# A change to a kernel

A Trainium2 kernel in raw Bass. Each change is traced through the code before it is run; then its result is given, and at the end why.

## The inputs

The reference program's inputs, by name, type and shape:

~~~text
x: float32 [32, 100, 512]
ctx_512: float32 [32, 361, 128]
L0_attn_wq: float32 [512, 16, 128]
L0_attn_wk: float32 [512, 16, 128]
L0_attn_wv: float32 [512, 16, 128]
L0_attn_wo: float32 [16, 128, 512]
L0_attn_q_scale: float32 [128]
L0_attn_k_scale: float32 [128]
L0_xattn_Wq: float32 [512, 512]
L0_xattn_Wkv_expand: float32 [1024, 128]
L0_xattn_Wout: float32 [512, 512]
L0_ffn_Wg: float32 [1408, 512]
L0_ffn_Wu: float32 [1408, 512]
L0_ffn_Wd: float32 [512, 1408]
L0_ffn_Wr: float32 [8, 512]
L0_ffn_Ag: float32 [8, 16, 512]
L0_ffn_Bg: float32 [8, 1408, 16]
L0_ffn_Au: float32 [8, 16, 512]
L0_ffn_Bu: float32 [8, 1408, 16]
L0_ffn_Ad: float32 [8, 16, 1408]
L0_ffn_Bd: float32 [8, 512, 16]
~~~

## The kernel

This version passes the check below. Parts that the changes do not touch are left out, as marked.

~~~python
from contextlib import ExitStack
import numpy as np
import concourse.bass as bass
from concourse import mybir
ALU = mybir.AluOpType
ACT = mybir.ActivationFunctionType
AX = mybir.AxisListType
F32 = mybir.dt.float32
F16 = mybir.dt.float16
BF16 = mybir.dt.bfloat16
P = 128
S = 100
E = 512
KC = E // P
H = 16
D = 128
HG = 4
NHG = H // HG
GB = 5
TILES = 25
# ... lines 21 to 23 left out
ROWS = 112
# ... lines 25 to 29 left out
FC = F // P
NE = 8
R = 16
L = 128
CD = E // H
# ... lines 35 to 37 left out
MEM = 53208
def tiles_of(nb):
    n = -(-nb * S // P)
    assert nb * S % n == 0
    return n, nb * S // n
# ... lines 43 to 58 left out
def decoder_layer(nc, x, wq, wk, wv, wo, q_scale, k_scale, ctxT_in, cwq, cwkv_in, cwo, wg, wu, wd,
                  ag, au, ad, bg, bu, bd, wr, x1, out):
    NB = x.shape[0] // S
    FULL, REST = NB // GB, NB % GB
    NT, TM = tiles_of(GB)
    GS = GB * S
    STEPS, ALL = NHG * NB, NHG * TILES
    assert NB * S == TILES * P and NB == 32
    with ExitStack() as ctx:
# ... lines 68 to 72 left out
        class Cut:
            def __init__(self, at):
                self.at = at
            def __call__(self, shape, dt=F32):
                n = int(np.prod(shape))
                words = n if dt == F32 else (n + 1) // 2
                ap = mem[:, self.at:self.at + words]
                self.at += words
                assert self.at <= MEM, self.at
                if dt != F32:
                    ap = ap.bitcast(dt)
                names = "abcd"[:len(shape)]
                sizes = {k: v for k, v in zip(names, shape)}
                return ap.rearrange(f"p ({' '.join(names)}) -> p {' '.join(names)}", **sizes)
        cut = Cut(0)
        ident = cut([P])
        ident16 = cut([P], BF16)
        mask = cut([HG, S], BF16)
# ... lines 91 to 105 left out
        cut = Cut(w0_at)
# ... lines 107 to 110 left out
        ag_hi, ag_lo = cut([KC, P], F16), cut([KC, P], F16)
        au_hi, au_lo = cut([KC, P], F16), cut([KC, P], F16)
# ... lines 113 to 123 left out
        cut = Cut(stages_at)
# ... lines 125 to 131 left out
        assert cut.at <= w1_at
        cut = Cut(w1_at)
# ... lines 134 to 139 left out
        shared_end = cut.at
        coT_hi, coT_lo = cut([KC, GS], F16), cut([KC, GS], F16)
        nrm = Cut(cut.at)([NT, E])
# ... lines 143 to 153 stand in the diff
        spread = Cut(cut.at)([NT, 4, NE, R])
        gb = cut([GS])
        ub = cut([GS])
# ... lines 157 to 160 left out
        tmp = cut([4, GS])
        cut = Cut(a_rest)
        xr = cut([3, E])
        probs = cut([HG, S])
        assert cut.at <= hb_at
        cut = Cut(hb_at)
        stage_b = Cut(cut.at)([2, 2048])
        cut = Cut(cut.at + -cut.at % 8)
        pT = cut([2, 2 * HG, ROWS], F16)
        p_split = cut([2, 2, HG, D], F16)
        assert cut.at <= hb_at + 2048
        cut = Cut(hb_at + 2048)
        xin = cut([3, E])
        cut = Cut(hb_at + 4096)
        cut = Cut(cut.at + -cut.at % 8)
# ... lines 176 to 191 left out
        mx = cut([HG])
        den = cut([HG])
        rden = cut([HG])
        ps = ctx.enter_context(nc.psum_tensor("ps", [P, 8, 512], F32))
        ps_v, ps_s, ps_w, ps_o = (ps[:, b, :] for b in range(4, 8))
        names = ("ident0 ident half scales qks wld0 wld1 whi wlo xin0 xin1 xin2 bst mv var rstd xn lnT xhi "
                 "xlo qp kp sqq sqk ss ms rr qf khi klo qhi qlo qkT0 qkT1 vp ve vb0 vb1 s mx sub exp den rden "
# ... lines 199 to 205 stand in the diff
        block = ctx.enter_context(nc.Block())
        FIRST_STEP = projected_step(0) - 4
        def turned_tile(n):
# ... lines 209 to 251 left out
        def fills_b(n):
            return sum(slot_b(k) == slot_b(n) for k in range(n + 1))
        def before_b(n):
            return max([k for k in range(n) if slot_b(k) == slot_b(n)], default=-1)
        def b_pieces_split(n):
            return [k for k, at in enumerate(B_SPLIT) if at == n]
        def b_pieces_loaded(n):
            return [k for k, at in enumerate(B_SPLIT) if at - 1 == n]
        def over_groups(eng, group):
            with eng.Fori(0, FULL - 1) as g:
                group(g, GB, GB)
            group(FULL - 1, GB, REST)
            if REST:
# ... lines 265 to 278 stand in the diff
            return [t for t in range(nt) if -(-(t + 1) * tm // S) <= nb - 1]
        w_src = [w.rearrange("(c p) n -> p c n", p=P) for w in (wq, wk, wv)]
        wo_src = wo.rearrange("(h d) n -> d h n", d=D)
# ... lines 282 to 285 left out
        def piece(k, hi):
# ... lines 287 to 291 left out
        B_PIECES = []
# ... lines 293 to 321 left out
        def beside_first(b):
            return range(len(B_PIECES))[B_IN_A + 2 * b:B_IN_A + 2 * b + 2]
        LINKS = 18
        @block.sync
        def _(sp):
# ... lines 327 to 337 left out
            def load_piece_b(n):
                src, chunks, width, _ = B_PIECES[n]
# ... lines 340 to 423 left out
            def layer(g, nb, nxt):
                nt, tm = tiles_of(nb)
                t0 = sp.snap(g * GS) if nxt == GB else g * GS
                b0 = sp.snap(g * GB) if nxt == GB else g * GB
                if nxt:
                    ahead, keys = rows_of(x1[GS:, :], t0, nxt), keys_of(b0, nxt, GB)
                    sp.wait_ge(c["v"], g * GB + nb)
                    load_keys(keys, nxt)
                    sp.wait_ge(c["moved"], g + 1)
                    sp.wait_ge(c["yn"], g * 2 * NT + 2 * nt)
                    load_rows(yn, ahead, nxt, "yn_in")
                    sp.wait_ge(c["lnT"], (g + 1) * 2 * NT + tiles_of(nxt)[0])
                    load_rows(yn, ahead, nxt, "y")
                sp.wait_ge(c["add"], g * NT + nt)
                b0 = sp.snap(g * GB) if nxt == GB else g * GB
                sp.dma_start(rows_of(out, b0 * S, nb), y[0:tm, 0:nt, :]).then_inc(c["out"], 16)
# ... lines 440 to 448 left out
        def _(pool):
# ... lines 450 to 452 left out
            pool.affine_select(out=ident[:, :], in_=ident[:, :], compare_op=ALU.not_equal, fill=1.0,
                               base=0, pattern=[[-1, P]], channel_multiplier=1).then_inc(s["ident"], 1)
# ... lines 455 to 459 left out
            pool.affine_select(out=ident16[:, :], in_=ident16[:, :], compare_op=ALU.not_equal,
                               fill=1.0, base=0, pattern=[[-1, P]],
                               channel_multiplier=1).then_inc(c["mask"], 1)
            pool.affine_select(out=mask[0:S, :, :], in_=mask[0:S, :, :], compare_op=ALU.is_ge,
                               fill=-1e30, base=0, pattern=[[0, HG], [-1, S]],
                               channel_multiplier=1).then_inc(c["mask"], 1)
# ... lines 466 to 473 left out
            def norm(n):
                pool.wait_ge(s["rden"], n + 1)
                pool.tensor_tensor(probs[0:S, :, :], probs[0:S, :, :],
                                   rden[0:S, :].unsqueeze(2).to_broadcast([S, HG, S]),
                                   ALU.mult).then_inc(s["norm"], 1)
            def probs_lo(n):
                pool.wait_ge(s["phi"], n + 1)
                pool.tensor_tensor(p_split[0:S, n % 2, 1, :, 0:S], probs[0:S, :, :],
                                   p_split[0:S, n % 2, 0, :, 0:S], ALU.subtract).then_inc(s["plo"], 1)
# ... lines 483 to 500 left out
            def layer(g, nb, nxt):
                gs = nb * S
                for j in range(FC):
                    for i in range(3):
                        if i == 0:
                            pool.wait_ge(c["sg0"], g * FC + j + 1)
                            pool.wait_ge(c["ub"], g * FC + j + 1)
                        else:
                            pool.wait_ge(c["sgs"], g * 2 * FC + 2 * j + i)
                            pool.wait_ge(c["us"], g * 2 * FC + 2 * j + i)
                        if j:
                            pool.wait_ge(c["hlo"], g * 3 * FC + 3 * (j - 1) + i + 1)
                        pool.tensor_tensor(hh[:, i, 0:gs], gate[:, i, 0:gs],
                                           ub[:, 0:gs] if i == 0 else up[:, i - 1, 0:gs],
                                           ALU.mult).then_inc(c["h"], 1)
                    if nxt and j == LN_STATS_CHUNK:
                        nt, tm = tiles_of(nxt)
                        power(0, nt, tm, (g + 1) * (NT + 1) + 1)
                if nxt:
# ... lines 520 to 531 stand in the diff
                    pool.wait_ge(c["out"], g * 16)
                pool.wait_ge(c["x2"], g * NT + nt)
                pool.tensor_tensor(y[0:tm, 0:nt, :], yn[0:tm, 0:nt, :],
# ... lines 535 to 541 stand in the diff
                act.wait_ge(s[f"wld{k % 2}"], 16 * (k // 2 + 1))
                if k >= 8:
                    act.wait_ge(s["w"], TILES * (k // 4 - 1))
                act.activation(piece(k, True), stages[:, k % 2, :, :], ACT.Copy,
                               scale=W_SCALE).then_inc(s["whi"], 1)
            def split_b_hi(n):
# ... lines 548 to 551 left out
                elif n == 6:
# ... lines 553 to 559 left out
                elif n == 15:
                    act.wait_ge(s["vp"], ALL)
                    act.wait_ge(s["kp"], ALL)
                else:
                    act.wait_ge(s["w"], ALL)
# ... lines 565 to 570 left out
            def rows_hi(u):
                act.wait_ge(s["lnT"], u + 1)
                act.activation(xT_hi[:, :, u * P:(u + 1) * P],
                               bank("rows", u).rearrange("p (c t) -> p c t", c=KC),
                               ACT.Copy).then_inc(s["xhi"], 1)
# ... lines 576 to 610 left out
            def take_o_hi(n):
# ... lines 612 to 619 left out
                op.then_inc(s["ohi"], 1)
# ... lines 621 to 639 left out
            def row_hi(count, t, tm, bank):
                act.wait_ge(c["lnT"], count + t + 1)
                act.activation(yT_hi[:, :, t * tm:(t + 1) * tm],
                               ps[:, bank, 0:KC * tm].rearrange("p (c t) -> p c t", c=KC),
                               ACT.Copy).then_inc(c["lnhi"], 1)
            def cross_attention(g, nb, last_nb):
# ... lines 646 to 649 left out
                for b in range(nb):
                    act.wait_ge(c["v"], g * GB + b + 1)
                    act.activation(cv[0:S, b, :], ps[0:S, 2 + b % 2, :], ACT.Copy,
                                   scale=CV_SCALE).then_inc(c["ve"], 1)
                if last_nb:
                    act.wait_ge(c["dsum"], g)
                    act.activation(d_hi[:, 0:last_nb * S], tmp[:, 0, 0:last_nb * S],
                                   ACT.Copy).then_inc(c["dhi"], 1)
                for m in range(KC):
                    act.wait_ge(c["qp"], g * KC + m + 1)
# ... lines 660 to 687 stand in the diff
                nt, tm = tiles_of(nb)
                gs = nb * S
                act.wait_ge(c["top"], g + 1)
                act.activation(rt["p"][0:tm, 0:nt, :], rt["p"][0:tm, 0:nt, :],
                               ACT.Exp).then_inc(c["rexp"], 1)
                for k in range(4):
                    act.wait_ge(c["mT"], g * 4 + k + 1)
                    act.activation(msk[:, k, 0:gs], ps[:, 2 + k % 2, 0:gs],
                                   ACT.Copy).then_inc(c["mTe"], 1)
                for i in range(4):
                    act.wait_ge(c["am"], g * 4 + i + 1)
                    act.activation(am_hi[:, i, 0:gs], tmp[:, i, 0:gs], ACT.Copy).then_inc(c["ahi"], 1)
                def half_h(i, jj):
# ... lines 701 to 703 left out
                    act.activation(hb_hi[:, jj, 0:gs] if i == 0 else hs_hi[:, i - 1, 0:gs],
                                   hh[:, i, 0:gs], ACT.Copy).then_inc(c["hhi"], 1)
                for j in range(FC):
                    act.wait_ge(c["base"], g * 2 * FC + 2 * j + 1)
                    if j:
                        act.wait_ge(c["gs"], g * 2 * FC + 2 * j)
                    act.activation(gb[:, 0:gs], ps[:, 0, 0:gs], ACT.Copy).then_inc(c["gb"], 1)
# ... lines 711 to 717 left out
                    act.wait_ge(c["base"], g * 2 * FC + 2 * j + 2)
# ... lines 719 to 731 left out
                else:
                    act.wait_ge(c["dsum"], g + 1)
                    act.activation(d_hi[:, 0:gs], tmp[:, 0, 0:gs], ACT.Copy).then_inc(c["dhi"], 1)
# ... lines 735 to 737 left out
        def _(dve):
# ... lines 739 to 743 left out
            def split_b_lo(n):
                _, _, _, parts = B_PIECES[n]
                dve.wait_ge(c["whi"], n + 1)
                for hi, lo, a, b in parts:
                    src = stage_b[:, slot_b(n), a:b]
                    if len(hi.shape) == 3:
                        src = src.rearrange("p (c n) -> p c n", c=hi.shape[1])
                    op = dve.scalar_tensor_tensor(out=lo, in0=src, scalar=W_SCALE, in1=hi,
                                                  op0=ALU.mult, op1=ALU.subtract)
                op.then_inc(c["wlo"], 1)
# ... lines 754 to 805 left out
            def subtract_max(n):
                sc = ps_s[0:S, 0:HG * S].rearrange("p (h t) -> p h t", h=HG)
                dve.wait_ge(s["s"], n + 1)
                dve.tensor_reduce(mx[0:S, :], sc, AX.X, ALU.max).then_inc(s["mx"], 1)
# ... lines 810 to 862 left out
            def row_lo(count, t, tm, bank):
                dve.wait_ge(c["lnhi"], count + t + 1)
                dve.tensor_tensor(yT_lo[:, :, t * tm:(t + 1) * tm],
                                  ps[:, bank, 0:KC * tm].rearrange("p (c t) -> p c t", c=KC),
                                  yT_hi[:, :, t * tm:(t + 1) * tm], ALU.subtract).then_inc(c["lnlo"], 1)
# ... lines 868 to 875 left out
            for n in range(FIRST_STEP, STEPS + 3):
# ... lines 877 to 887 left out
                if n == -4:
                    dve.wait_ge(s["scales"], 32)
                    dve.tensor_tensor(qks[:, :], qf[:, 0, :], qf[:, 1, :],
                                      ALU.mult).then_inc(s["qks"], 1)
# ... lines 892 to 906 left out
                for k in b_pieces_split(n):
                    split_b_lo(k)
                for u in projected_at(n):
                    sum_squares(u, 0)
                if n == B_STATS:
                    first_stats(0, GB)
                if n == B_NORM:
                    first_rows(0, GB)
            def add_out(g, t, tm):
# ... lines 916 to 922 stand in the diff
                dve.wait_ge(c["ad"], g * FC + FC)
                for i in range(2):
                    dve.scalar_tensor_tensor(out=tmp[:, i, 0:gs], in0=ps[:, 6 + i, 0:gs],
                                             scalar=LORA / W_SCALE, in1=msk[:, 2 + i, 0:gs],
                                             op0=ALU.mult, op1=ALU.mult).then_inc(c["dt"], 1)
                dve.wait_ge(c["dt"], g * 2 + 2)
                dve.tensor_tensor(tmp[:, 0, 0:gs], tmp[:, 0, 0:gs], tmp[:, 1, 0:gs],
                                  ALU.add).then_inc(c["dsum"], 1)
                dve.wait_ge(c["dhi"], g + 1)
                dve.tensor_tensor(d_lo[:, 0:gs], tmp[:, 0, 0:gs], d_hi[:, 0:gs],
                                  ALU.subtract).then_inc(c["dlo"], 1)
            def cross_attention(g, nb, last_nb):
                nt, tm = tiles_of(nb)
                gs = nb * S
                for t in range(min(nt, 2)):
                    row_lo(g * 2 * NT, t, tm, t)
                for m in range(KC):
                    dve.wait_ge(c["ck"], g * KC + m + 1)
                    dve.tensor_copy(ckT[:, m, 0:gs], ps[:, 2 + m, 0:gs]).then_inc(c["cke"], 1)
                for t in range(2, nt):
# ... lines 943 to 972 stand in the diff
                                             scalar=1 / (CV_SCALE * W_SCALE), in1=yn[0:tm, t, :],
                                             op0=ALU.mult, op1=ALU.add).then_inc(c["x2"], 1)
                    dve.wait_ge(c["x2"], g * NT + t + 1)
# ... lines 976 to 1016 stand in the diff
                dve.wait_ge(c["rl"], g + 1)
                chain = [g * LINKS]
                def link(ins):
# ... lines 1020 to 1022 left out
                def wide(name):
                    return col[name][0:tm, 0:nt].unsqueeze(2).to_broadcast([tm, nt, NE])
                dve.wait_ge(c["rank"], NE)
                lg, p, a, z = (rt[n][0:tm, 0:nt, :] for n in "lpab")
                link(dve.tensor_scalar(lg, ps[0:tm, 6, 0:nt * NE].rearrange("p (t e) -> p t e", e=NE),
                                       1 / (X_SCALE * W_SCALE), None, ALU.mult))
                link(dve.tensor_reduce(col["m"][0:tm, 0:nt], lg, AX.X, ALU.max))
                dve.tensor_tensor(p, lg, wide("m"), ALU.subtract).then_inc(c["top"], 1)
# ... lines 1031 to 1034 left out
                for k, w in enumerate(("w1", "w2")):
# ... lines 1036 to 1039 left out
                    link(dve.tensor_tensor(sel[k][0:tm, 0:nt, :], a, wide("m"), ALU.is_equal))
                    link(dve.tensor_tensor(sel[2 + k][0:tm, 0:nt, :], sel[k][0:tm, 0:nt, :], wide(w),
                                           ALU.mult))
                    if k == 0:
                        link(dve.scalar_tensor_tensor(out=p, in0=sel[0][0:tm, 0:nt, :], scalar=-2.0,
                                                      in1=p, op0=ALU.mult, op1=ALU.add))
                for k in range(4):
                    dve.tensor_copy(spread[0:tm, 0:nt, k, :, :],
                                    sel[k][0:tm, 0:nt, :].unsqueeze(3).to_broadcast([tm, nt, NE, R])
                                    ).then_inc(c["spread"], 1)
                for i in range(4):
# ... lines 1051 to 1057 stand in the diff
                for i in range(4):
                    dve.wait_ge(c["ahi"], g * 4 + i + 1)
                    dve.tensor_tensor(am_lo[:, i, 0:gs], tmp[:, i, 0:gs], am_hi[:, i, 0:gs],
                                      ALU.subtract).then_inc(c["alo"], 1)
                def lo_h(i, j):
# ... lines 1063 to 1065 left out
                    dve.tensor_tensor(lo, hh[:, i, 0:gs], hi, ALU.subtract).then_inc(c["hlo"], 1)
                for j in range(FC):
# ... lines 1068 to 1070 left out
                    for i in (1, 2):
# ... lines 1072 to 1075 left out
                        dve.tensor_tensor(gate[:, i, 0:gs], ps[:, 2 * i, 0:gs], gb[:, 0:gs],
                                          ALU.add).then_inc(c["gs"], 1)
                        dve.wait_ge(c["ub"], g * FC + j + 1)
                        dve.scalar_tensor_tensor(out=up[:, i - 1, 0:gs], in0=ps[:, 2 * i + 1, 0:gs],
                                                 scalar=H_SCALE / (X_SCALE * W_SCALE),
                                                 in1=ub[:, 0:gs], op0=ALU.mult,
                                                 op1=ALU.add).then_inc(c["us"], 1)
# ... lines 1083 to 1099 left out
        def _(pe):
            pe.wait_ge(s["ident"], 1)
            def three(out_ap, pairs):
                mm = None
                for i, (ah, al, bh, bl) in enumerate(pairs):
                    pe.matmul(out_ap, ah, bh, start=(i == 0), stop=False)
                    pe.matmul(out_ap, ah, bl, start=False, stop=False)
                    mm = pe.matmul(out_ap, al, bh, start=False, stop=(i == len(pairs) - 1))
# ... lines 1108 to 1112 left out
            def turn_rows(u):
                pe.wait_ge(s["xn"], u + 1)
                bank_free("rows", u)
                for e in range(KC):
                    mm = pe.transpose(bank("rows", u)[:, e * P:(e + 1) * P], xin[:, u % 3, e * P:(e + 1) * P],
# ... lines 1118 to 1130 left out
            def scores(n):
                hg, b = divmod(n, NB)
                u, first = hg * TILES + (b * S + S - 1) // P, hg * TILES + b * S // P
                at = first % SLOTS * P + b * S % P
                for k in (u - 1, u):
                    if k >= 0:
                        pe.wait_ge(s[f"qkT{k % 2}"], turned(k))
                if n:
                    pe.wait_ge(s["sub"], n)
                for h in range(HG):
                    q_hi, q_lo, k_hi, k_lo = (qkT[:, i * HG + h, at:at + S] for i in range(4))
                    mm = three(ps_s[0:S, h * S:(h + 1) * S], [(q_hi, q_lo, k_hi, k_lo)])
                mm.then_inc(s["s"], 1)
# ... lines 1144 to 1154 left out
            def mix_values(n):
# ... lines 1156 to 1161 left out
                if n:
                    pe.wait_ge(s["olo"], n)
                for h in range(HG):
                    a, b = h * D, (h + 1) * D
                    mm = three(ps_o[:, h * S:(h + 1) * S],
                               [(v[0:S, n % 3, 0, a:b], v[0:S, n % 3, 1, a:b],
                                 pT[0:S, n % 2, h, 0:S], pT[0:S, n % 2, HG + h, 0:S])])
                mm.then_inc(s["o"], 1)
            def project_wo(w):
# ... lines 1171 to 1173 left out
                pe.wait_ge(s["olo"], hg * NB + (t * P + P - 1) // S + 1)
                if w:
                    pe.wait_ge(s["add"], w)
# ... lines 1177 to 1192 left out
            pe.wait_ge(s["add"], ALL)
            pe.wait_ge(c["wlo"], B_FIRST)
            pe.wait_ge(c["wkv"], 16)
            pe.wait_ge(c["mask"], 5)
            def turn_row(count, src, t, tm, bank):
                pe.wait_ge(c["yn"], count + t + 1)
                for e in range(KC):
                    mm = pe.transpose(ps[:, bank, e * tm:(e + 1) * tm],
                                      src[0:tm, t, e * P:(e + 1) * P], ident[0:tm, 0:tm])
                mm.then_inc(c["lnT"], 1)
            def chunks(w):
                return [w[:, e, :] for e in range(KC)]
            def wide(out_ap, w_hi, w_lo, a, b, gs):
                return three(out_ap, [(w_hi[e][:, a:b], w_lo[e][:, a:b],
                                       yT_hi[:, e, 0:gs], yT_lo[:, e, 0:gs]) for e in range(KC)])
            def project_out(g, piece, tm):
# ... lines 1209 to 1223 stand in the diff
                pe.wait_ge(c["hlo"], g * 3 * FC + 3 * j + 3)
                for i in range(2):
                    pe.matmul(ps[:, 6 + i, 0:gs], ad_hi[:, j, :], hs_hi[:, i, 0:gs],
# ... lines 1227 to 1229 left out
                    mm = pe.matmul(ps[:, 6 + i, 0:gs], ad_lo[:, j, :], hs_hi[:, i, 0:gs],
                                   start=False, stop=(j == FC - 1))
                mm.then_inc(c["ad"], 1)
            def cross_attention(g, nb, last_nb):
                nt, tm = tiles_of(nb)
                gs = nb * S
                made = [0]
                def some_out(n):
                    for _ in range(n if last_nb else 0):
                        project_out(g - 1, made[0], tiles_of(last_nb)[1])
                        made[0] += 1
# ... lines 1241 to 1250 left out
                for m in range(KC):
                    pe.matmul(ps[:, 2 + m, 0:gs], cwkv[:, m * P:(m + 1) * P], ctxT[:, 0:gs],
                              start=True, stop=True).then_inc(c["ck"], 1)
                if last_nb:
                    down_factors(g - 1, last_nb * S, FC - 1)
                for t in range(2, nt):
                    pe.wait_ge(c["lnlo"], g * 2 * NT + t - 1)
                    turn_row(g * 2 * NT, yn, t, tm, t % 2)
                for b in range(nb):
                    if b < 2:
                        pe.wait_ge(c["cke"], g * KC + b + 1)
                    else:
                        pe.wait_ge(c["ve"], g * GB + b - 1)
                    pe.matmul(ps[0:S, 2 + b % 2, :], ctxT[:, b * S:(b + 1) * S], cwkv[:, E:2 * E],
                              start=True, stop=True).then_inc(c["v"], 1)
                pe.wait_ge(c["lnlo"], g * 2 * NT + nt)
                for m in range(KC):
                    if m == 2:
# ... lines 1269 to 1347 stand in the diff
                for k in range(4):
                    pe.wait_ge(c["spread"], g * 4 + k + 1)
                    if k >= 2:
                        pe.wait_ge(c["mTe"], g * 4 + k - 1)
                    for t in range(nt):
                        mm = pe.transpose(ps[:, 2 + k % 2, t * tm:(t + 1) * tm],
                                          spread[0:tm, t, k, :, :].rearrange("p e r -> p (e r)"),
                                          ident[0:tm, 0:tm])
                    mm.then_inc(c["mT"], 1)
                for j in range(FC):
# ... lines 1358 to 1361 left out
                    wide(ps[:, 0, 0:gs], wg_hi, wg_lo, f0, f1, gs).then_inc(c["base"], 1)
                    if j:
                        pe.wait_ge(c["ub"], g * FC + j)
                    wide(ps[:, 1, 0:gs], wu_hi, wu_lo, f0, f1, gs).then_inc(c["base"], 1)
# ... lines 1366 to 1426 left out
~~~

## The check

Each version is built for the chip and then run in the instruction-level simulator with its race detector on. The run must end, and the outputs must be finite and agree with the reference within bounds. A version can fail by a data race, a semaphore race, a deadlock, NaN or inf, wrong values, a read of memory that it has not written, or a refusal by the build. The simulator fills memory that was never written with NaN and refuses most reads of bytes that still belong to an earlier tile.

## Change 1, to the kernel above

~~~diff
--- before.py
+++ after.py
@@ -143,11 +143,14 @@
         qpT = cut([KC, GS])
         ckT = cut([KC, GS])
         cv = cut([GB, E])
-        cprobs = cut([4, HG, S])
         cpT = cut([4, HG, S])
-        cmx = cut([4, HG])
-        cden = cut([4, HG])
-        crden = cut([4, HG])
+        co, cden_r = cut([KC, S]), cut([KC, S])
+        mxT = cut([S])
+        masked = cut([HG, S])
+        cut = Cut(MEM - 560)
+        minus = cut([HG, S])
+        ones = cut([CD])
+        mxs = cut([4, CD])
         cut = Cut(shared_end)
         am_hi, am_lo = cut([4, GS], F16), cut([4, GS], F16)
         msk = cut([4, GS])
@@ -199,7 +202,7 @@
                  "norm phi plo pz pT0 pT1 vlo o ohi olo w xr0 xr1 xr2 add st0 st1 st2")
         s = {n: sem("s_" + n) for n in names.split()}
         names = ("wld0 wld1 whi wlo wkv mask rank y yn_in ctx out bst mv var rstd yn lnT lnhi lnlo "
-                 "qp qpe ck cke v ve sc mx sub exp den rden norm pT pTe pv ohi olo w x2 "
+                 "qp qpe ck cke v ve const sc masked mx mxT mxe st exp causal pv rden co ohi olo w x2 "
                  "rl top rexp chain spread mT mTe a am ahi alo base gb sg0 ub lora gs us sgs "
                  "h hhi hlo ad dt dsum dhi dlo yp add moved")
         c = {n: sem("c_" + n) for n in names.split()}
@@ -265,14 +268,19 @@
                 group(FULL, REST, 0)
         LN_STATS_CHUNK, LN_ROWS_CHUNK = FC - 5, FC - 4
         OUT_PIECES = NT * (FC + 1)
-        OUT_AT, OUT_AFTER = {}, (6, 6)
+        OUT_FIRST, OUT_AT, OUT_AFTER = 4, {}, {}
+        OUT_AT[GB] = [[4, 1, 3]] + [[3, 1, 3]] * (GB - 2) + [[3, 1, 0]]
+        OUT_AT[REST] = [[8, 2, 5]] + [[6, 1, 5]] * (REST - 2) + [[8, 2, 0]]
         for nb in (GB, REST):
-            n = (OUT_PIECES - sum(OUT_AFTER)) // (nb + 1) // 6
-            OUT_AT[nb] = [[0, 0, 0, 0, 6 * n]] + [[n, n, n, n, 2 * n]] * (nb - 1) + [[n, n, n, 0, 3 * n]]
-            assert sum(map(sum, OUT_AT[nb])) + sum(OUT_AFTER) == OUT_PIECES
+            rest = OUT_PIECES - OUT_FIRST - sum(map(sum, OUT_AT[nb]))
+            OUT_AFTER[nb] = (rest - rest // 2, rest // 2)
         def out_tiles_at(b, nb, last_nb):
-            done = [sum(map(sum, OUT_AT[nb][:n])) // (FC + 1) for n in (max(b - 1, 0), b)]
-            return range(*done) if last_nb else range(0)
+            made = [OUT_FIRST + sum(map(sum, OUT_AT[nb][:n])) + sum(OUT_AT[nb][n][:2])
+                    for n in range(nb)] + [OUT_PIECES - OUT_AFTER[nb][1], OUT_PIECES]
+            done = [0] + [n // (FC + 1) for n in made]
+            return range(done[b], done[b + 1]) if last_nb else range(0)
+        def out_bank(t):
+            return (7, 4)[t % 2]
         QP_BANKS = (0, 1, 4, 5)
         def early_tiles(nb):
             nt, tm = tiles_of(nb)
@@ -520,12 +528,24 @@
                     cross_attention(g + 1, nxt, nb)
             def cross_attention(g, nb, last_nb):
                 nt, tm = tiles_of(nb)
+                if not last_nb:
+                    pool.wait_ge(s["add"], ALL)
+                pool.memset(ones[0:S, :], 1.0).then_inc(c["const"], 1)
+                pool.memset(mxs[0:S, :, :], 0.0).then_inc(c["const"], 1)
+                pool.memset(minus[:, :, :], 0.0).then_inc(c["const"], 1)
+                for i in range(4):
+                    pool.wait_ge(c["const"], g * 7 + 3 + i)
+                    pool.affine_select(out=minus[:, :, :], in_=minus[:, :, :],
+                                       compare_op=ALU.not_equal, fill=-1.0, base=-i * CD,
+                                       pattern=[[-1, HG], [0, S]],
+                                       channel_multiplier=1).then_inc(c["const"], 1)
                 for b in range(nb):
                     for i in range(4):
-                        pool.wait_ge(c["rden"], g * 4 * GB + 4 * b + i + 1)
-                        pool.tensor_tensor(cprobs[0:S, i, :, :], cprobs[0:S, i, :, :],
-                                           crden[0:S, i, :].unsqueeze(2).to_broadcast([S, HG, S]),
-                                           ALU.mult).then_inc(c["norm"], 1)
+                        pool.wait_ge(c["exp"], g * 4 * GB + 4 * b + i + 1)
+                        pool.affine_select(out=cpT[0:S, i, :, :], in_=cpT[0:S, i, :, :],
+                                           compare_op=ALU.is_ge, fill=0.0, base=0,
+                                           pattern=[[0, HG], [1, S]],
+                                           channel_multiplier=-1).then_inc(c["causal"], 1)
                 for t in range(nt):
                     power(t, t + 1, tm, g * (NT + 1) + t + 2)
                 if last_nb:
@@ -535,7 +555,10 @@
                                    one[0:tm, :].unsqueeze(2).to_broadcast([tm, nt, E]),
                                    ALU.mult).then_inc(c["moved"], 1)
             cross_attention(0, GB, 0)
-            over_groups(pool, layer)
+            for g in range(FULL):
+                layer(g, GB, GB if g < FULL - 1 else REST)
+            if REST:
+                layer(FULL, REST, 0)
         @block.scalar
         def _(act):
             def split_hi(k):
@@ -660,28 +683,22 @@
                     act.activation(qpT[:, m, 0:gs], ps[:, QP_BANKS[m], 0:gs], ACT.Copy,
                                    scale=float(CD) ** -0.5 / (X_SCALE * W_SCALE)
                                    ).then_inc(c["qpe"], 1)
-                for b in range(nb + 1):
-                    for i in range(4):
-                        if b:
-                            r = 4 * (b - 1) + i
-                            act.wait_ge(c["pT"], g * 4 * GB + r + 1)
-                            if b >= 2:
-                                act.wait_ge(c["pv"], g * 4 * GB + 4 * (b - 1))
-                            act.activation(cpT[0:S, i, :, :],
-                                           ps[0:S, 4 + i % 2, 0:HG * S].rearrange(
-                                               "p (h t) -> p h t", h=HG),
-                                           ACT.Copy).then_inc(c["pTe"], 1)
-                        if b < nb:
-                            act.wait_ge(c["sub"], g * 4 * GB + 4 * b + i + 1)
-                            act.activation(cprobs[0:S, i, :, :], cprobs[0:S, i, :, :],
-                                           ACT.Exp).then_inc(c["exp"], 1)
+                def take_o(b):
+                    act.wait_ge(c["co"], g * GB + b + 1)
+                    act.activation(coT_hi[:, :, b * S:(b + 1) * S], co[:, :, :],
+                                   ACT.Copy).then_inc(c["ohi"], 1)
+                for b in range(nb):
                     for n in (beside_first(b) if not last_nb else []):
                         split_b_hi(n)
                     if b:
-                        act.wait_ge(c["pv"], g * 4 * GB + 4 * b)
-                        act.activation(coT_hi[:, :, (b - 1) * S:b * S],
-                                       ps[:, 6, 0:KC * S].rearrange("p (c t) -> p c t", c=KC),
-                                       ACT.Copy).then_inc(c["ohi"], 1)
+                        act.wait_ge(c["pv"], g * GB + b)
+                        take_o(b - 1)
+                    for i in range(4):
+                        act.wait_ge(c["st"], g * 4 * GB + 4 * b + i + 1)
+                        act.activation(cpT[0:S, i, :, :],
+                                       ps[0:S, i, 0:HG * S].rearrange("p (h t) -> p h t", h=HG),
+                                       ACT.Exp).then_inc(c["exp"], 1)
+                take_o(nb - 1)
                 for t in range(nt):
                     row_hi(g * 2 * NT + nt, t, tm, t)
             def layer(g, nb, nxt):
@@ -916,7 +933,7 @@
                 if t == 0:
                     dve.wait_ge(c["moved"], g + 1)
                 dve.wait_ge(c["yp"], g * NT + t + 1)
-                dve.scalar_tensor_tensor(out=y[0:tm, t, :], in0=ps[0:tm, 7, :],
+                dve.scalar_tensor_tensor(out=y[0:tm, t, :], in0=ps[0:tm, out_bank(t), :],
                                          scalar=1 / (H_SCALE * W_SCALE), in1=y[0:tm, t, :],
                                          op0=ALU.mult, op1=ALU.add).then_inc(c["add"], 1)
             def sum_down(g, gs):
@@ -943,30 +960,40 @@
                     row_lo(g * 2 * NT, t, tm, t % 2)
                 if last_nb:
                     sum_down(g - 1, last_nb * S)
-                def take_o(b):
-                    dve.wait_ge(c["ohi"], g * GB + b + 1)
-                    dve.tensor_tensor(coT_lo[:, :, b * S:(b + 1) * S],
-                                      ps[:, 6, 0:KC * S].rearrange("p (c t) -> p c t", c=KC),
-                                      coT_hi[:, :, b * S:(b + 1) * S],
-                                      ALU.subtract).then_inc(c["olo"], 1)
-                def shift_scores(b, i):
+                def largest_scores(b, i):
                     n = g * 4 * GB + 4 * b + i
                     sc = ps[0:S, i, 0:HG * S].rearrange("p (h t) -> p h t", h=HG)
                     dve.wait_ge(c["sc"], n + 1)
-                    dve.tensor_reduce(cmx[0:S, i, :], sc, AX.X, ALU.max).then_inc(c["mx"], 1)
+                    if b or i:
+                        dve.wait_ge(c["mx"], n)
+                    dve.tensor_tensor(masked[0:S, :, :], sc, mask[0:S, :, :],
+                                      ALU.add).then_inc(c["masked"], 1)
+                    if b and i == 0:
+                        dve.wait_ge(c["mxT"], g * GB + b)
+                    dve.wait_ge(c["masked"], n + 1)
+                    dve.tensor_reduce(mxs[0:S, i, 0:HG], masked[0:S, :, :], AX.X,
+                                      ALU.max).then_inc(c["mx"], 1)
+                def take_largest(b):
+                    dve.wait_ge(c["mxT"], g * GB + b + 1)
                     if b:
-                        dve.wait_ge(c["pT"], n - 3)
-                    dve.wait_ge(c["mx"], n + 1)
-                    dve.tensor_tensor(cprobs[0:S, i, :, :], sc,
-                                      cmx[0:S, i, :].unsqueeze(2).to_broadcast([S, HG, S]),
-                                      ALU.subtract).then_inc(c["sub"], 1)
-                def sum_probs(b, i):
-                    n = g * 4 * GB + 4 * b + i
-                    dve.wait_ge(c["exp"], n + 1)
-                    dve.tensor_reduce(cden[0:S, i, :], cprobs[0:S, i, :, :], AX.X,
-                                      ALU.add).then_inc(c["den"], 1)
-                    dve.wait_ge(c["den"], n + 1)
-                    dve.reciprocal(crden[0:S, i, :], cden[0:S, i, :]).then_inc(c["rden"], 1)
+                        dve.wait_ge(c["st"], g * 4 * GB + 4 * b)
+                    dve.tensor_copy(mxT[:, :], ps[:, 0, KC * S:(KC + 1) * S]).then_inc(c["mxe"], 1)
+                def divide(b):
+                    dve.wait_ge(c["pv"], g * GB + b + 1)
+                    if b:
+                        dve.wait_ge(c["olo"], g * GB + b)
+                    dve.reciprocal(cden_r[:, :, :],
+                                   ps[:, 5, 0:KC * S].rearrange("p (c t) -> p c t", c=KC)
+                                   ).then_inc(c["rden"], 1)
+                    dve.wait_ge(c["rden"], g * GB + b + 1)
+                    dve.tensor_tensor(co[:, :, :],
+                                      ps[:, 6, 0:KC * S].rearrange("p (c t) -> p c t", c=KC),
+                                      cden_r[:, :, :], ALU.mult).then_inc(c["co"], 1)
+                def take_o(b):
+                    dve.wait_ge(c["ohi"], g * GB + b + 1)
+                    dve.tensor_tensor(coT_lo[:, :, b * S:(b + 1) * S], co[:, :, :],
+                                      coT_hi[:, :, b * S:(b + 1) * S],
+                                      ALU.subtract).then_inc(c["olo"], 1)
                 def add_residual(t):
                     dve.wait_ge(c["w"], g * NT + t + 1)
                     dve.scalar_tensor_tensor(out=yn[0:tm, t, :], in0=ps[0:tm, t, :],
@@ -976,41 +1003,44 @@
                     row_stats(g * 2 * NT + nt + t, t, t + 1, tm)
                 def norm(t):
                     norm_row(nrm, t, tm, g * (NT + 1) + t + 2)
-                early = early_tiles(nb)
-                for b in range(nb + 1):
+                def some_out(b):
                     for t in out_tiles_at(b, nb, last_nb):
                         add_out(g - 1, t, tiles_of(last_nb)[1])
-                    if b < nb:
-                        for i in range(4):
-                            shift_scores(b, i)
-                            if i:
-                                sum_probs(b, i - 1)
-                        sum_probs(b, 3)
-                        for n in (beside_first(b) if not last_nb else []):
-                            split_b_lo(n)
-                    else:
-                        dve.wait_ge(c["y"], g * 16 + 16)
-                        for k, t in enumerate(early):
-                            add_residual(t)
-                            if k == 1:
-                                norm(early[0])
+                early = early_tiles(nb)
+                dve.wait_ge(c["const"], g * 7 + 7)
+                for b in range(nb):
+                    for i in range(4):
+                        largest_scores(b, i)
+                    take_largest(b)
+                    if b:
+                        divide(b - 1)
+                    some_out(b)
                     if b:
                         take_o(b - 1)
-                for t in out_tiles_at(nb + 1, nb, last_nb):
-                    add_out(g - 1, t, tiles_of(last_nb)[1])
-                for t in early[len(early) > 1:]:
+                    for n in (beside_first(b) if not last_nb else []):
+                        split_b_lo(n)
+                dve.wait_ge(c["y"], g * 16 + 16)
+                for t in early[:2]:
+                    add_residual(t)
+                norm(early[0])
+                divide(nb - 1)
+                take_o(nb - 1)
+                for t in early[1:2]:
+                    norm(t)
+                for t in early[2:]:
+                    add_residual(t)
+                for t in early[:2]:
+                    row_lo(g * 2 * NT + nt, t, tm, t)
+                for t in early[2:]:
                     norm(t)
                 for t in range(len(early), nt):
                     add_residual(t)
-                for t in early:
-                    if t < 2:
-                        row_lo(g * 2 * NT + nt, t, tm, t)
+                some_out(nb)
                 for t in range(len(early), nt):
                     norm(t)
                 for t in range(min(2, len(early)), nt):
                     row_lo(g * 2 * NT + nt, t, tm, t)
-                if last_nb:
-                    add_out(g - 1, tiles_of(last_nb)[0] - 1, tiles_of(last_nb)[1])
+                some_out(nb + 1)
             def layer(g, nb, nxt):
                 nt, tm = tiles_of(nb)
                 gs = nb * S
@@ -1051,7 +1081,7 @@
                     if i == 0:
                         dve.wait_ge(c["mTe"], g * 4 + 4)
                         dve.wait_ge(c["a"], g * 2 + 2)
-                    dve.scalar_tensor_tensor(out=tmp[:, i, 0:gs], in0=ps[:, 4 + i // 2, 0:gs],
+                    dve.scalar_tensor_tensor(out=tmp[:, i, 0:gs], in0=ps[:, 5 - i // 2, 0:gs],
                                              scalar=X_SCALE * LORA / (X_SCALE * W_SCALE),
                                              in1=msk[:, i % 2, 0:gs], op0=ALU.mult,
                                              op1=ALU.mult).then_inc(c["am"], 1)
@@ -1209,15 +1239,17 @@
                 t, j = divmod(piece, FC + 1)
                 a, b = t * tm, (t + 1) * tm
                 if piece == 0:
+                    pe.wait_ge(c["dsum"], g + 1)
+                if piece == FC:
                     pe.wait_ge(c["dlo"], g + 1)
-                elif j == 0:
-                    pe.wait_ge(c["add"], g * NT + t)
+                if j == 0 and t >= 2:
+                    pe.wait_ge(c["add"], g * NT + t - 1)
                 h_hi, h_lo, w_hi, w_lo = ((hb_hi[:, j, a:b], hb_lo[:, j, a:b], wd_hi[:, j, :],
                                            wd_lo[:, j, :]) if j < FC else
                                           (d_hi[:, a:b], d_lo[:, a:b], bd_hi[:, :], bd_lo[:, :]))
-                pe.matmul(ps[0:tm, 7, :], h_hi, w_hi, start=(j == 0), stop=False)
-                pe.matmul(ps[0:tm, 7, :], h_hi, w_lo, start=False, stop=False)
-                mm = pe.matmul(ps[0:tm, 7, :], h_lo, w_hi, start=False, stop=(j == FC))
+                pe.matmul(ps[0:tm, out_bank(t), :], h_hi, w_hi, start=(j == 0), stop=False)
+                pe.matmul(ps[0:tm, out_bank(t), :], h_hi, w_lo, start=False, stop=False)
+                mm = pe.matmul(ps[0:tm, out_bank(t), :], h_lo, w_hi, start=False, stop=(j == FC))
                 if j == FC:
                     mm.then_inc(c["yp"], 1)
             def down_factors(g, gs, j):
@@ -1269,79 +1301,100 @@
                         pe.wait_ge(c["cke"], g * KC + KC)
                     wide(ps[:, QP_BANKS[m], 0:gs], chunks(cwq_hi), chunks(cwq_lo), m * P, (m + 1) * P, gs
                          ).then_inc(c["qp"], 1)
+                some_out(OUT_FIRST)
                 pe.wait_ge(c["ve"], g * GB + nb)
                 pe.wait_ge(c["cke"], g * KC + KC)
                 pe.wait_ge(c["qpe"], g * KC + KC)
+                def scores(b):
+                    for i in range(4):
+                        if b:
+                            pe.wait_ge(c["exp"], g * 4 * GB + 4 * (b - 1) + i + 1)
+                    for m in range(KC):
+                        for i in range(4):
+                            r0 = i * CD
+                            mm = pe.matmul(ps[0:S, i, m * S:(m + 1) * S],
+                                           qpT[r0:r0 + CD, m, b * S:(b + 1) * S],
+                                           ckT[r0:r0 + CD, m, b * S:(b + 1) * S],
+                                           start=True, stop=True)
+                            if m == KC - 1:
+                                mm.then_inc(c["sc"], 1)
+                def largest(b):
+                    pe.wait_ge(c["mx"], g * 4 * GB + 4 * b + 4)
+                    pe.transpose(ps[:, 0, KC * S:(KC + 1) * S],
+                                 mxs[0:S, :, :].rearrange("p i k -> p (i k)"),
+                                 ident[0:S, 0:S]).then_inc(c["mxT"], 1)
+                def shifted_scores(b):
+                    pe.wait_ge(c["mxe"], g * GB + b + 1)
+                    for m in range(KC):
+                        for i in range(4):
+                            r0 = i * CD
+                            pe.matmul(ps[0:S, i, m * S:(m + 1) * S],
+                                      ckT[r0:r0 + CD, m, b * S:(b + 1) * S],
+                                      qpT[r0:r0 + CD, m, b * S:(b + 1) * S],
+                                      start=True, stop=False)
+                        for i in range(4):
+                            r0 = i * CD
+                            mm = pe.matmul(ps[0:S, i, m * S:(m + 1) * S],
+                                           minus[r0:r0 + CD, m, :], mxT[r0:r0 + CD, :],
+                                           start=False, stop=True)
+                            if m == KC - 1:
+                                mm.then_inc(c["st"], 1)
                 def mix(b):
-                    pe.wait_ge(c["pTe"], g * 4 * GB + 4 * b)
-                    if b >= 2:
-                        pe.wait_ge(c["olo"], g * GB + b - 1)
+                    pe.wait_ge(c["causal"], g * 4 * GB + 4 * b + 4)
+                    if b:
+                        pe.wait_ge(c["co"], g * GB + b)
                     for m in range(KC):
                         for i in range(4):
                             h = 4 * m + i
-                            mm = pe.matmul(ps[i * CD:(i + 1) * CD, 6, m * S:(m + 1) * S],
-                                           cv[0:S, b - 1, h * CD:(h + 1) * CD], cpT[0:S, i, m, :],
+                            pe.matmul(ps[i * CD:(i + 1) * CD, 6, m * S:(m + 1) * S],
+                                      cv[0:S, b, h * CD:(h + 1) * CD], cpT[0:S, i, m, :],
+                                      start=True, stop=True)
+                    for m in range(KC):
+                        for i in range(4):
+                            mm = pe.matmul(ps[i * CD:(i + 1) * CD, 5, m * S:(m + 1) * S],
+                                           ones[0:S, :], cpT[0:S, i, m, :],
                                            start=True, stop=True)
-                            if m == KC - 1:
-                                mm.then_inc(c["pv"], 1)
+                    mm.then_inc(c["pv"], 1)
                 def project(t):
+                    pe.wait_ge(c["exp"], g * 4 * GB + 4 * (nb - 1) + t + 1)
                     pe.wait_ge(c["olo"], g * GB + -(-(t + 1) * tm // S))
                     three(ps[0:tm, t, :], [
                         (coT_hi[:, e, t * tm:(t + 1) * tm], coT_lo[:, e, t * tm:(t + 1) * tm],
                          cwo_hi[:, e, :], cwo_lo[:, e, :]) for e in range(KC)]).then_inc(c["w"], 1)
                 early = early_tiles(nb)
-                for b in range(nb + 1):
-                    if b < nb:
-                        for i in range(4):
-                            if b:
-                                pe.wait_ge(c["sub"], g * 4 * GB + 4 * (b - 1) + i + 1)
-                            pe.matmul(ps[0:S, i, 0:HG * S], ident16[0:S, 0:S],
-                                      mask[0:S, :, :].rearrange("p h k -> p (h k)"),
-                                      start=True, stop=False)
-                        for m in range(KC):
-                            for i in range(4):
-                                r0 = i * CD
-                                mm = pe.matmul(ps[0:S, i, m * S:(m + 1) * S],
-                                               qpT[r0:r0 + CD, m, b * S:(b + 1) * S],
-                                               ckT[r0:r0 + CD, m, b * S:(b + 1) * S],
-                                               start=False, stop=(m == KC - 1))
-                                if m == KC - 1:
-                                    mm.then_inc(c["sc"], 1)
-                    for i in range(4):
-                        if b:
-                            pe.wait_ge(c["norm"], g * 4 * GB + 4 * (b - 1) + i + 1)
-                            if i >= 2:
-                                pe.wait_ge(c["pTe"], g * 4 * GB + 4 * (b - 1) + i - 1)
-                            for m in range(KC):
-                                mm = pe.transpose(ps[0:S, 4 + i % 2, m * S:(m + 1) * S],
-                                                  cprobs[0:S, i, m, :], ident[0:S, 0:S])
-                            mm.then_inc(c["pT"], 1)
-                            if b == nb and 1 <= i <= len(early):
-                                if i == 1:
-                                    pe.wait_ge(c["sub"], g * 4 * GB + 4 * nb)
-                                project(early[i - 1])
-                        some_out(OUT_AT[nb][b][i])
+                for b in range(nb):
+                    scores(b)
                     if b:
-                        mix(b)
-                    some_out(OUT_AT[nb][b][4])
+                        mix(b - 1)
+                    some_out(OUT_AT[nb][b][0])
+                    largest(b)
+                    some_out(OUT_AT[nb][b][1])
+                    shifted_scores(b)
+                    some_out(OUT_AT[nb][b][2])
                 for t in early[:2]:
-                    turn_row(g * 2 * NT + nt, nrm, t, tm, t)
+                    project(t)
+                mix(nb - 1)
+                for t in early[2:]:
+                    project(t)
+                turn_row(g * 2 * NT + nt, nrm, 0, tm, 0)
                 for t in range(len(early), nt):
                     project(t)
-                some_out(OUT_AFTER[0])
+                for t in early[1:2]:
+                    turn_row(g * 2 * NT + nt, nrm, t, tm, t)
+                some_out(OUT_AFTER[nb][0])
                 for t in range(min(2, len(early)), nt):
                     turn_row(g * 2 * NT + nt, nrm, t, tm, t)
-                some_out(OUT_AFTER[1])
+                some_out(OUT_AFTER[nb][1])
                 pe.wait_ge(c["lnlo"], g * 2 * NT + 2 * nt)
                 for t in range(nt):
                     mm = three(ps[0:tm, 6, t * NE:(t + 1) * NE], [
                         (yT_hi[:, e, t * tm:(t + 1) * tm], yT_lo[:, e, t * tm:(t + 1) * tm],
                          wr_hi[:, e, :], wr_lo[:, e, :]) for e in range(KC)])
                 mm.then_inc(c["rl"], 1)
-                wide(ps[:, 4, 0:gs], chunks(ag_hi), chunks(ag_lo), 0, P, gs).then_inc(c["a"], 1)
-                wide(ps[:, 5, 0:gs], chunks(au_hi), chunks(au_lo), 0, P, gs).then_inc(c["a"], 1)
+                wide(ps[:, 5, 0:gs], chunks(ag_hi), chunks(ag_lo), 0, P, gs).then_inc(c["a"], 1)
                 if last_nb:
                     pe.wait_ge(c["add"], (g - 1) * NT + tiles_of(last_nb)[0])
+                wide(ps[:, 4, 0:gs], chunks(au_hi), chunks(au_lo), 0, P, gs).then_inc(c["a"], 1)
             def layer(g, nb, nxt):
                 nt, tm = tiles_of(nb)
                 gs = nb * S
~~~

### Trace

1. The diff, hunk by hunk.
- Buffers: `cprobs`, `cmx`, `cden`, `crden` go. `co`, `cden_r`, `mxT`, `masked` arrive, and `minus`, `ones`, `mxs` are placed at `MEM - 560`.
- Semaphores: `sub den norm pT pTe` go; `const masked mxT mxe st causal co` come.
- Output schedule: `OUT_FIRST`, `OUT_AT`, `OUT_AFTER`, `out_tiles_at`, `out_bank` (7, 4).
- Pool: constants, causal select instead of normalisation, unrolled groups.
- ACT: exp from PSUM banks 0-3 into `cpT`; `take_o` from `co`.
- DVE: add_out bank, masked max, mxT copy, divide, new tail order, `am` banks swapped.
- PE: project_out waits and banks, scores, largest, shifted_scores, mix, tail order, `a` banks swapped.

2. Space. Before: cprobs 1600 + cpT 1600 + 48 = 3248 words. Now: cpT 1600 + 400 + 400 + 100 + 400 = 2900. The sequential part shrinks by 348. The tail block is 400 + 32 + 128 = 560 words, ending exactly at MEM. From `shared_end` the cross-attention part is 2000 + 2048 + 2000 + 2000 + 2560 + 2900 = 13508 words. Could `masked` reach MEM-560? Only if `shared_end` exceeds 39140; the old version required at most 39352. The value sits in left-out lines, so this narrow window cannot be excluded.

3. Does the tail block meet layer data? `tmp` is 2000 words and last in its area, so the last 560 words can only touch tmp[3] and 60 words of tmp[2]. `sum_down` uses only tmp[0] and tmp[1]. The readers of tmp[2:4] (`ahi`, `alo`) precede the h work that Pool waits for before its next memset. In the other direction, `am` writes wait for `c["a"]`, issued by PE after all `minus` reads. For group 0, `pool.wait_ge(s["add"], ALL)` guards the memsets.

4. Constants. Each group gives 3 memsets and 4 selects, 7 increments; waits are 7g+3 to 7g+6, and DVE waits for 7g+7. The select has value p - 32i - h, so minus[32i+m, m, :] = -1. The transpose of `mxs` puts head (i,m) on partition 32i+m, so `minus` times `mxT` gives -max[q] on every key row. All 128 columns of `mxs` are written (zeros, then 0:HG). Signs and layout agree.

5. Does DVE read `mask` before it is written? It waits for `sc`; PE had waited for `c["mask"]` 5 before any of those. Closed. `ones` is read in mix(0), after scores(1), which follows exp, st and mxe, hence DVE's const wait.

6. Accumulation in banks 0-3. For each m, four `start=True, stop=False` matmuls go to four different banks, then four `start=False` ones complete them. The next start in a bank comes after its group closed. The Trainium skill's page on PSUM says `first_mm` clears bits for the whole bank, not data, so finished columns survive. Row tile i always writes bank i, so two row tiles do not share a bank. The transpose into bank 0, columns 400:500, waits for mx 4b+4.

7. Bank readers. DVE reads scores after sc; PE overwrites after mx and mxe. ACT reads bank i after st, and PE is then in other banks; scores(b+1) waits for all four exps. mxT is rewritten after st 4b. mxs is rewritten after mxT b. cpT is rewritten after pv b, and mix reads it after causal 4b+4. Causal keeps q-k >= 0, with key as partition: correct. Masked entries may be large after exp but the select replaces them.

8. divide and take_o. Banks 5 and 6 are read after pv b+1; mix(b+1) waits for co b+1. `co` is rewritten after olo b, and that DVE operation itself waited for ohi. The sum by `ones` reaches all 32 partitions of each head. No stale denominator.

9. Output counts. The old assertion gives 36n+12 = 4(FC+1), hence FC+1 = 9n+3 (12 or 21, say); 12 gives F=1408, the natural size for E=512. This is an inference. Then OUT_PIECES = 48. GB: made = 9, 16, 23, 30, 37, 43, 48, so done = 0,0,1,1,2,3,3,4: tile 0 at b=1, tile 1 at b=3, tile 2 at b=4, tile 3 last. Piece 24 comes in the third slot of b=2 and waits for tile 0, added at b=1. Piece 36 comes in the second slot of b=4 and waits for tile 1, added at b=3. Neither cycles.

10. REST, nb=2: made = 14, 29, 39, 48, so one tile per call. Piece 24 in b=1 slot 0 waits for tile 0, added at b=0 (piece 11 is made in slot 0). Piece 36 in OUT_AFTER waits for tile 1, added at b=1. Tile 2 needs piece 35, in the same first batch of ten.

11. Banks 7 and 4. Piece 0 waits for dsum, so DVE has left banks 6 and 7; d_hi/d_lo are first needed at piece FC, which waits for dlo. Bank 4 starts at piece 12, after the qpe wait. Is the last tile in bank 4 hit by `a`? ag now goes to bank 5, and au to bank 4 only after `add` reaches the full count. DVE's `5 - i // 2` matches.

12. Tail for GB: early = [0,1,2]. project(0), (1), (2) need olo 2, 3, 4; take_o(3) gives 4 inside the loop. DVE add_residual(0), (1), norm(0), then divide(4) on pv from mix(4). ACT take_o(4), olo 5, project(3). turn_row(1) waits for norm(1), which DVE reaches after take_o(4). Row_lo(0), (1) follow. Each project(t) waits for the exp that read bank t. The REST tail with early = [0] runs: project(0), mix(1), turn_row(0), project(1), batch, turn_row(1). No cycle.

13. Middle loop, b=4: ACT needs pv 4 and co 4; divide(3) follows take_largest(4), fed by PE after mix(3). Pool's causal loop ends before power(0), and DVE needs power only after the last st. No circular wait. Pool unrolled by hand runs the same groups: 6 of five with last nxt=2, then REST.

14. Same-engine hazards: `masked` waits on mx n before rewriting and on masked n+1 before the reduce; rden is waited for before the multiply. The first `masked` write of a group follows d_lo's read of tmp[0] without a direct wait; whether they overlap depends on left-out offsets.

15. Weighing: every count, bank and ordering that is printed closes. The riskiest access is PE's accumulation of `minus` times `mxT` in banks 0-3, closed by `pe.wait_ge(c["mxe"], g * GB + b + 1)`. What remains is placement near MEM-560. The forecast is a pass.

Verdict before the run: it passes the check (chance of passing: 77 in 100).

### Result

The version passed the check.

## Why change 1 passed

A near version failed with a data race:

~~~text
PsumBankConflict: PSUM bank conflict (core 0): PE WRITE(ps) and the earlier DVE READ(ps) both use PSUM bank 4, partitions 0-31, and nothing orders them: the earlier instruction is DVE instruction #2691 and engine PE is only synchronized with DVE instructions through #2690.
[cut]
~~~

From that version to this one:

~~~diff
--- before.py
+++ after.py
@@ -978,5 +978,5 @@
                     if b:
                         dve.wait_ge(c["st"], g * 4 * GB + 4 * b)
-                    dve.tensor_copy(mxT[:, :], ps[:, 5, KC * S:(KC + 1) * S]).then_inc(c["mxe"], 1)
+                    dve.tensor_copy(mxT[:, :], ps[:, 0, KC * S:(KC + 1) * S]).then_inc(c["mxe"], 1)
                 def divide(b):
                     dve.wait_ge(c["pv"], g * GB + b + 1)
@@ -1082,5 +1082,5 @@
                         dve.wait_ge(c["mTe"], g * 4 + 4)
                         dve.wait_ge(c["a"], g * 2 + 2)
-                    dve.scalar_tensor_tensor(out=tmp[:, i, 0:gs], in0=ps[:, 4 + i // 2, 0:gs],
+                    dve.scalar_tensor_tensor(out=tmp[:, i, 0:gs], in0=ps[:, 5 - i // 2, 0:gs],
                                              scalar=X_SCALE * LORA / (X_SCALE * W_SCALE),
                                              in1=msk[:, i % 2, 0:gs], op0=ALU.mult,
@@ -1321,5 +1321,5 @@
                 def largest(b):
                     pe.wait_ge(c["mx"], g * 4 * GB + 4 * b + 4)
-                    pe.transpose(ps[:, 5, KC * S:(KC + 1) * S],
+                    pe.transpose(ps[:, 0, KC * S:(KC + 1) * S],
                                  mxs[0:S, :, :].rearrange("p i k -> p (i k)"),
                                  ident[0:S, 0:S]).then_inc(c["mxT"], 1)
@@ -1392,8 +1392,8 @@
                          wr_hi[:, e, :], wr_lo[:, e, :]) for e in range(KC)])
                 mm.then_inc(c["rl"], 1)
-                wide(ps[:, 4, 0:gs], chunks(ag_hi), chunks(ag_lo), 0, P, gs).then_inc(c["a"], 1)
-                wide(ps[:, 5, 0:gs], chunks(au_hi), chunks(au_lo), 0, P, gs).then_inc(c["a"], 1)
+                wide(ps[:, 5, 0:gs], chunks(ag_hi), chunks(ag_lo), 0, P, gs).then_inc(c["a"], 1)
                 if last_nb:
                     pe.wait_ge(c["add"], (g - 1) * NT + tiles_of(last_nb)[0])
+                wide(ps[:, 4, 0:gs], chunks(au_hi), chunks(au_lo), 0, P, gs).then_inc(c["a"], 1)
             def layer(g, nb, nxt):
                 nt, tm = tiles_of(nb)
~~~

The riskiest place is the last output tile. The change alternates output banks with `return (7, 4)[t % 2]`, so tile 3 of the previous group ends in bank 4. DVE reads it in `some_out(nb + 1)`, after its last `row_lo`. PE's wait `pe.wait_ge(c["lnlo"], g * 2 * NT + 2 * nt)` covers DVE only through that `row_lo`.

The near version then wrote the `ag` product to bank 4 before waiting for `add`. Its message fits: PE was synchronised through DVE #2690, and the bank 4 read was #2691. These are likely the last `row_lo` and the `add_out` right behind it; the message names neither.

Here the `ag` product goes to bank 5, and `au` enters bank 4 only after `pe.wait_ge(c["add"], (g - 1) * NT + tiles_of(last_nb)[0])`. The reader follows the swap with `5 - i // 2`. Bank 5's last reader, `divide(nb - 1)`, precedes the group's last `nt` increments of `lnlo` on DVE. The kernel before the change accumulated output in bank 7 alone, so `a` could enter bank 4 early.

The deciding rule, from the message and the Trainium skill's PSUM page, is that two engines touching one bank and quadrant must be ordered.

On a chip. No chip run of this version is shown, and a pass in the simulator leaves that open.

The trace in hindsight. Step 11 decided it: it asked whether the last tile in bank 4 is hit by `a`, and closed that with the `add` wait.

Step 2 is false in "13508 words". `nrm = Cut(cut.at)([NT, E])` does not advance `cut`, so the sum is 11460. The limits become 41188 for "39140" and 41400 for "39352". The overlap of `nrm` with `qpT` was thus missed; `dve.wait_ge(c["w"], g * NT + t + 1)` orders the first `norm` behind the last `qpT` reads.

Steps 9 to 11 use a guessed FC+1 = 12; steps 2, 3 and 14 rest partly on left-out offsets. The pass settles the placement doubt near `MEM - 560` for the simulator.

To carry over. When a change moves accumulations into a second PSUM bank, find the last read of that bank by another engine and check that the next writer waits for that read, not for the instruction just before it.
